# A change to a kernel

A Trainium2 kernel in raw Bass for eight cores. Each change is traced through the code before it is run; then its result is given, and at the end why.

## The inputs

From the reference program:

~~~python
kernel_name = 'mk_seq_preln_d1_jaxref_1024_80472a'
def setup_inputs(seed: int = 0):
    np.random.seed(seed)
    _w = jnp.asarray
    def _L0_attn_setup():
        import jax, jax.numpy as jnp
        import numpy as np
        B, S, D, H, DH, FF = (4, 4096, 1024, 16, 64, 4096)
        EPS = 1e-06
        def _layer_norm(x, g, b):
            m = jnp.mean(x, axis=-1, keepdims=True)
            v = jnp.mean(jnp.square(x - m), axis=-1, keepdims=True)
            return (x - m) * jax.lax.rsqrt(v + 1e-05) * g + b
        key = jax.random.key(seed)
        ks = jax.random.split(key, 8)
        s = 0.02
        return {'src': jax.random.normal(ks[0], (B, S, D), dtype=jnp.float32), 'Wq': jax.random.normal(ks[1], (D, H * DH), dtype=jnp.float32) * s, 'bq': jnp.zeros((H * DH,), jnp.float32), 'Wk': jax.random.normal(ks[2], (D, H * DH), dtype=jnp.float32) * s, 'bk': jnp.zeros((H * DH,), jnp.float32), 'Wv': jax.random.normal(ks[3], (D, H * DH), dtype=jnp.float32) * s, 'bv': jnp.zeros((H * DH,), jnp.float32), 'Wo': jax.random.normal(ks[4], (H * DH, D), dtype=jnp.float32) * s, 'bo': jnp.zeros((D,), jnp.float32), 'W1': jax.random.normal(ks[5], (D, FF), dtype=jnp.float32) * s, 'b1': jnp.zeros((FF,), jnp.float32), 'W2': jax.random.normal(ks[6], (FF, D), dtype=jnp.float32) * s, 'b2': jnp.zeros((D,), jnp.float32), 'g1': jnp.ones((D,), jnp.float32), 'be1': jnp.zeros((D,), jnp.float32), 'g2': jnp.ones((D,), jnp.float32), 'be2': jnp.zeros((D,), jnp.float32)}
    _L0_attn_in = _L0_attn_setup()
    def _L0_ffn_setup():
        import jax, jax.numpy as jnp
        import numpy as np
        R = 64
        key = jax.random.key(seed)
        k1, k2, k3 = jax.random.split(key, 3)
        B, S, D_IN, D_OUT = (8, 4096, 1024, 1024)
        x = jax.random.normal(k1, (B, S, D_IN), dtype=jnp.float32)
        weight = jax.random.normal(k2, (D_OUT, D_IN), dtype=jnp.float32) * (1.0 / np.sqrt(D_IN))
        disha = jax.random.normal(k3, (R, D_OUT), dtype=jnp.float32) * 0.01
        return {'x': x, 'weight': weight, 'disha': disha}
    _L0_ffn_in = _L0_ffn_setup()
    _d = {
        "L0_attn_src": _L0_attn_in["src"],
        "L0_attn_Wq": _L0_attn_in["Wq"],
        "L0_attn_bq": _L0_attn_in["bq"],
        "L0_attn_Wk": _L0_attn_in["Wk"],
        "L0_attn_bk": _L0_attn_in["bk"],
        "L0_attn_Wv": _L0_attn_in["Wv"],
        "L0_attn_bv": _L0_attn_in["bv"],
        "L0_attn_Wo": _L0_attn_in["Wo"],
        "L0_attn_bo": _L0_attn_in["bo"],
        "L0_attn_W1": _L0_attn_in["W1"],
        "L0_attn_b1": _L0_attn_in["b1"],
        "L0_attn_W2": _L0_attn_in["W2"],
        "L0_attn_b2": _L0_attn_in["b2"],
        "L0_attn_g1": _L0_attn_in["g1"],
        "L0_attn_be1": _L0_attn_in["be1"],
        "L0_attn_g2": _L0_attn_in["g2"],
        "L0_attn_be2": _L0_attn_in["be2"],
        "L0_ffn_weight": _L0_ffn_in["weight"],
        "L0_ffn_disha": _L0_ffn_in["disha"],
    }
    _x0 = _d["L0_attn_src"]
    _d["L0_attn_src"] = jax.random.normal(jax.random.fold_in(jax.random.key(seed), 1), (8, 4096, 1024), dtype=_x0.dtype)
    del _x0
    return _d
~~~

## The kernel

This version passes the check below. Parts that the changes do not touch are left out, as marked.

~~~python
import contextlib
import numpy as np
import ml_dtypes
import concourse.bass as bass
import concourse.mybir as mybir
from concourse.bass_utils import run_bass_kernel_spmd
F32 = mybir.dt.float32
BF16 = mybir.dt.bfloat16
U8 = mybir.dt.uint8
AF = mybir.ActivationFunctionType
ALU = mybir.AluOpType
S, D, P, T, H, DH, FF = 4096, 1024, 128, 32, 16, 64, 4096
NCH = D // P
NFCH = FF // P
NSUP = T // 2
LAG = 5
HALF = 512
EPS_LN = 1e-5
EPS_Z = 1e-6
BF = np.dtype(ml_dtypes.bfloat16)
def build_nc():
    nc = bass.Bass("TRN2", target_bir_lowering=False, dynamic_dma_scratch_size=2048)
    x_d = nc.dram_tensor("x", [S, D], F32, kind="ExternalInput").ap()
    wq_d = nc.dram_tensor("Wq", [D, D], F32, kind="ExternalInput").ap()
    wk_d = nc.dram_tensor("Wk", [D, D], F32, kind="ExternalInput").ap()
    wv_d = nc.dram_tensor("Wv", [D, D], F32, kind="ExternalInput").ap()
    wo_d = nc.dram_tensor("Wo", [D, D], F32, kind="ExternalInput").ap()
    w1_d = nc.dram_tensor("W1", [D, FF], F32, kind="ExternalInput").ap()
    w2_d = nc.dram_tensor("W2", [FF, D], F32, kind="ExternalInput").ap()
    wf_d = nc.dram_tensor("WfT", [D, D], F32, kind="ExternalInput").ap()
    dsh_d = nc.dram_tensor("disha2", [P, D], F32, kind="ExternalInput").ap()
    bqb_d = nc.dram_tensor("bqr", [P, D], F32, kind="ExternalInput").ap()
    bvc_d = nc.dram_tensor("bvc", [P, NCH], F32, kind="ExternalInput").ap()
    b1_d = nc.dram_tensor("b1c", [P, NFCH], F32, kind="ExternalInput").ap()
    bkb_d = nc.dram_tensor("bkr", [P, D], F32, kind="ExternalInput").ap()
    bob_d = nc.dram_tensor("bor", [P, D], F32, kind="ExternalInput").ap()
    b2b_d = nc.dram_tensor("b2r", [P, D], F32, kind="ExternalInput").ap()
    g1_d = nc.dram_tensor("g1r", [P, D], F32, kind="ExternalInput").ap()
    be1_d = nc.dram_tensor("be1r", [P, D], F32, kind="ExternalInput").ap()
    g2_d = nc.dram_tensor("g2r", [P, D], F32, kind="ExternalInput").ap()
    be2_d = nc.dram_tensor("be2r", [P, D], F32, kind="ExternalInput").ap()
    idb_d = nc.dram_tensor("identb", [P, P], BF16, kind="ExternalInput").ap()
    one_d = nc.dram_tensor("onesb", [P, P], BF16, kind="ExternalInput").ap()
    shr_d = nc.dram_tensor("shareb", [P, P], BF16, kind="ExternalInput").ap()
    out_d = nc.dram_tensor("out", [S, D], F32, kind="ExternalOutput").ap()
    q_d = nc.dram_tensor("q_s", [T, P, D], BF16, kind="Internal").ap()
    xb_d = nc.dram_tensor("xb_s", [T, P, D], F32, kind="Internal").ap()
    ARENA = 227072
    es = contextlib.ExitStack()
    with es:
        arena = es.enter_context(nc.sbuf_tensor("arena", [P, ARENA], U8))
        av = arena.ap()
        def VF(off, n):
            return av[:, off:off + 4 * n].bitcast(F32)
        def VB(off, n):
            return av[:, off:off + 2 * n].bitcast(BF16)
        def chunks(v):
            return v.rearrange("p (c s) -> p c s", c=NCH)
        w2_v = [VB(2048 * c, D) for c in range(NFCH)]
        REG = [65536 + 16384 * r for r in range(6)]
        w1_v = [chunks(VB(REG[j], NCH * D)) for j in range(4)]
        m_v = chunks(VB(REG[4], NCH * D))
        wf_v = chunks(VB(REG[5], NCH * D))
        wk_v = chunks(VB(REG[1], NCH * D))
        wv_v = chunks(VB(REG[4], NCH * D))
        wq_v = chunks(VB(REG[5], NCH * D))
        wo_v = chunks(VB(REG[2], NCH * D))
        W = 163840
# ... lines 69 to 129 left out
        psY = es.enter_context(nc.psum_tensor("psY", [P, 2048], F32))
        psH = es.enter_context(nc.psum_tensor("psH", [P, 1024], F32))
        psS = es.enter_context(nc.psum_tensor("psS", [P, 1024], F32))
        psK, psV = psY[:, 0:1024], psY[:, 1024:2048]
        ybank = [psY[:, 512 * k:512 * (k + 1)] for k in range(4)]
        hbank = [psH[:, 0:256], psH[:, 512:768]]
        sbank = [psS[:, 0:512], psS[:, 512:1024]]
        sbf = [psS.ap().bitcast(BF16)[:, 1024 * k:1024 * (k + 1)] for k in range(2)]
        hbf = [psH.ap().bitcast(BF16)[:, 1024 * k:1024 * (k + 1)] for k in range(2)]
        psT = sbf[1]
        def sema(name):
            return es.enter_context(nc.semaphore(name))
        s_id, s_const, s_rows = sema("id_in"), sema("const_in"), sema("rows_in")
        s_wk = [sema("wk_in%d" % w) for w in range(NCH)]
        s_wv = [sema("wv_in%d" % w) for w in range(NCH)]
        s_wq, s_wo = sema("wq_in"), sema("wo_in")
        s_w2, s_w2b, s_w1 = sema("w2_in"), sema("w2_in_last"), [sema("w1_in%d" % j) for j in range(4)]
        s_x = [sema("x_in%d" % k) for k in range(8)]
        s_x01, s_xeo, s_be2 = [sema("x0_out"), sema("x1_out")], sema("xe_out"), sema("be2_in")
        s_xbst = sema("xb_out")
        s_qst, s_qn = [sema("q_out0"), sema("q_out1")], [sema("q_in0"), sema("q_in1")]
        s_qt = [sema("qT0"), sema("qT1")]
        s_bq, s_g1, s_g2, s_bo, s_b2 = (sema("bq_in"), sema("g1_in"), sema("g2_in"),
                                        sema("bo_in"), sema("b2_in"))
        s_xs, s_xb = [sema("xs_in0"), sema("xs_in1")], sema("xb_in")
        s_wf, s_dsh = [sema("wf_in%d" % k) for k in range(3)], sema("dsh_in")
        s_out = [sema("out0"), sema("out1")]
        s_tr = [sema("srcT0"), sema("srcT1")]
        s_tx, s_tn = [sema("x1T0"), sema("x1T1")], [sema("nT0"), sema("nT1")]
        a_mem, a_bn, a_var, a_ln, a_rstd = (sema("a_mem"), sema("a_bn"), sema("a_var"),
                                            sema("a_ln"), sema("a_rstd"))
        a_src, a_tr, a_ev, a_k, a_v, a_z = (sema("a_src"), sema("a_tr"), sema("a_ev"),
                                            sema("a_k"), sema("a_v"), sema("a_z"))
        a_ke, a_kb, a_vb, a_kv, a_ks, a_xb = (sema("a_ke"), sema("a_kb"), sema("a_vb"),
                                              sema("a_kv"), sema("a_ks"), sema("a_xb"))
        a_q, a_qz, a_qe, a_qt = sema("a_q"), sema("a_qz"), sema("a_qe"), sema("a_qt")
        a_bq, a_bs, a_nmu, a_nma = sema("a_bq"), sema("a_bs"), sema("a_nmu"), sema("a_nma")
        f_hi, f_lo, f_kr, f_kc, f_kv, f_kvz = (
            sema("f_hi"), sema("f_lo"), sema("f_kr"), sema("f_kc"), sema("f_kv"), sema("f_kvz"))
        f_nm, f_m, f_me, f_md, f_pr, f_mem = (
            sema("f_nm"), sema("f_m"), sema("f_me"), sema("f_md"), sema("f_pr"), sema("f_mem"))
        b_h, b_g, b_y, b_yd = sema("b_h"), sema("b_g"), sema("b_y"), sema("b_yd")
        b_src, b_bo, b_at, b_t, b_bnt, b_mvt, b_rt = (sema("b_src"), sema("b_bo"), sema("b_at"),
                                                      sema("b_t"), sema("b_bnt"), sema("b_mvt"),
                                                      sema("b_rt"))
        b_gt, b_x1, b_x1b, b_b2, b_tx, b_xT = (sema("b_gt"), sema("b_x1"), sema("b_x1b"),
                                               sema("b_b2"), sema("b_tx"), sema("b_xT"))
        b_pr, b_den, b_de, b_rc, b_qh = (sema("b_pr"), sema("b_den"), sema("b_de"), sema("b_rc"),
                                         sema("b_qh"))
        b_qtr, b_qT = sema("b_qtr"), sema("b_qT")
        b_u, b_bnu, b_mvu, b_ru, b_gu, b_xa = (sema("b_u"), sema("b_bnu"), sema("b_mvu"),
                                               sema("b_ru"), sema("b_gu"), sema("b_xa"))
        b_bnx, b_mvx, b_rx, b_n, b_tn, b_nT, b_wf, b_o = (
            sema("b_bnx"), sema("b_mvx"), sema("b_rx"), sema("b_n"), sema("b_tn"), sema("b_nT"),
            sema("b_wf"), sema("b_o"))
        e_cen, e_tn, e_nT, s_oe = sema("e_cen"), sema("e_tn"), sema("e_nT"), sema("oe_out")
        b_ws, b_et, b_eu, b_ex = sema("b_ws"), sema("b_et"), sema("b_eu"), sema("b_ex")
        def home(j, sub):
            return slot[2 * (j % 3) + sub]
        def side(j):
            if j == NSUP - 1:
                return slot[2 * ((j + 1) % 3) + 1]
            return slot[2 * ((j + 2) % 3) + 1]
        def q_raw(j, sub):
            if j < 2:
                return slot[5].bitcast(BF16)[:, sub * D:(sub + 1) * D]
            return qf[1] if sub == 0 else home(j, 1).bitcast(BF16)[:, 0:D]
        def k_bank(t):
            return [psK, psV, psH.ap(), psK][t] if t < 4 else psK
        def v_bank(t):
            return [psV, psH.ap(), psK, psV, psK][t] if t < 5 else psV
        def eq(t):
            return eqj if t >= T - LAG else eqs
        def q_bank(t):
            return psV if t in (T - 4, T - 3, T - 1) else psS.ap()
        def q_val(t):
            return zfq if t < T - LAG else q_bank(t)
        def x_buf(t):
            return xe[t - 2] if 2 <= t < 8 else xbuf[t % 2]
        def x_sem(t):
            return s_x[t if t < 8 else t % 2]
        def x_done(eng, t):
            eng.wait_ge(x_sem(t), 16 if t < 8 else 16 * (t // 2 - 2))
        def k_buf(t):
            return kx[t - 2] if 2 <= t < 6 else kbf[t % 2]
        def z_buf(t):
            return zf1 if t in (1, 3, 5) else zf
        def e_buf(t):
            return ebf1 if t in (1, 3, 5) else ebf
        def k_free(eng, t, done):
            if t >= 8:
                eng.wait_ge(done, t - 1)
            elif t >= 6:
                eng.wait_ge(done, t - 5)
        def sync_a(sy):
            def x_load(t):
                if t >= 10:
                    sy.wait_ge(a_xb, t - 1)
                    sy.wait_ge(a_src, t - 1)
                elif t >= 8:
                    sy.wait_ge(s_x01[t - 8], 16)
                sy.dma_start(x_buf(t)[:, :], x_d[t * P:(t + 1) * P, :]).then_inc(x_sem(t), 16)
            def x_keep(t):
                sy.wait_ge(a_xb, t + 1)
                if t >= 8:
                    sy.dma_start(xb_d[t], xbst[:, :]).then_inc(s_xbst, 16)
                else:
                    sy.dma_start(xb_d[t], x_buf(t)[:, :]
                                 ).then_inc(s_x01[t] if t < 2 else s_xeo, 16)
            def src_turn(t):
                g, lo = t // 4, (t % 4) * P
                sy.wait_ge(a_src, t + 1)
                if t >= 8:
                    sy.wait_ge(a_q, t - 7)
                sy.dma_start_transpose(srcT[g % 2][:, :, lo:lo + P], srcbf[t % 2][:, :]
                                       ).then_inc(s_tr[t % 2], 16)
            x_load(0)
            sy.dma_start(identb[:, :], idb_d).then_inc(s_id, 16)
            x_load(1)
            x_load(2)
            sy.wait_ge(s_wk[4], 16)
            x_load(3)
            sy.dma_start(bk1b[:, :], bkb_d).then_inc(s_const, 16)
            x_load(4)
            x_load(5)
            sy.wait_ge(s_wv[5], 16)
            x_load(6)
            sy.dma_start(be2b[:, :], be2_d).then_inc(s_be2, 16)
            x_load(7)
            sy.dma_start(bq1b[:, :], bqb_d).then_inc(s_bq, 16)
            for dst, src in [(onesb, one_d), (b1c, b1_d), (bvc, bvc_d), (shareb, shr_d)]:
                sy.dma_start(dst[:, :], src).then_inc(s_rows, 16)
            x_keep(0)
            x_keep(1)
            src_turn(6)
            x_load(8)
            x_load(9)
            src_turn(7)
            for t in range(2, 6):
                x_keep(t)
            src_turn(8)
            x_keep(6)
            x_keep(7)
            for t in range(8, T):
                if t >= 9:
                    src_turn(t)
                x_keep(t)
                if t < T - 2:
                    x_load(t + 2)
        def pool_a(gp):
            def k_sum(t):
                gp.wait_ge(a_kb, t + 1)
                if t == 0:
                    gp.tensor_copy(kacc[:, :], kbf[0][:, :]).then_inc(a_ks, 1)
                else:
                    gp.wait_ge(a_ks, t)
                    gp.tensor_tensor(kacc[:, :], kacc[:, :], k_buf(t)[:, :],
                                     ALU.add).then_inc(a_ks, 1)
            def w2_load(c):
                gp.dma_start(w2_v[c][:, :], w2_d[c * P:(c + 1) * P, :]).then_inc(s_w2, 16)
            def w_load(t):
                if t == 20:
                    gp.wait_ge(s_xeo, 96)
                    gp.wait_ge(a_bs, 5)
                if t < 28:
                    w2_load(t - 6)
                if 8 <= t < 16:
                    w = t - 8
                    gp.dma_start(wo_v[:, w, :], wo_d[w * P:(w + 1) * P, :]).then_inc(s_wo, 16)
                elif 16 <= t < 24:
                    w = t - 16
                    gp.dma_start(w1_v[0][:, w, :],
                                 w1_d[w * P:(w + 1) * P, 0:D]).then_inc(s_w1[0], 16)
                elif 24 <= t < 29:
                    w2_load(t - 2)
            gp.wait_ge(s_x[0], 16)
            for w in range(NCH):
                gp.dma_start(wk_v[:, w, :], wk_d[w * P:(w + 1) * P, :]).then_inc(s_wk[w], 16)
            for w in range(NCH):
                gp.dma_start(wv_v[:, w, :], wv_d[w * P:(w + 1) * P, :]).then_inc(s_wv[w], 16)
            for w in range(NCH):
                gp.dma_start(wq_v[:, w, :], wq_d[w * P:(w + 1) * P, :]).then_inc(s_wq, 16)
            gp.wait_ge(a_kb, 4)
            for t in range(4):
                k_sum(t)
            for t in range(4, T - 2):
                k_sum(t)
                if t >= 6:
                    w_load(t)
            w2_load(27)
            w2_load(28)
        def q_exp(sc, t):
            if t < T - LAG:
                sc.wait_ge(a_qz, t + 1)
            else:
                sc.wait_ge(a_q, t + 1)
            if t >= 1:
                sc.wait_ge(a_qt, t)
            if t == T - LAG:
                sc.wait_ge(f_kr, 1)
            sc.activation(eq(t)[:, :], q_val(t), AF.Exp, bias=-1.0).then_inc(a_qe, 1)
        def q_store(eng, t):
            eng.wait_ge(a_qt, t + 1)
            eng.dma_start(q_d[t], qn[t % 2][:, :]).then_inc(s_qst[t % 2], 16)
        def act_a(sc):
            def rstd(t):
                sc.wait_ge(a_var, t + 1)
                sc.activation(r0c[:, t:t + 1], r0c[:, t:t + 1], AF.Ln, bias=EPS_LN).then_inc(a_ln, 1)
                sc.wait_ge(a_ln, t + 1)
                sc.activation(r0c[:, t:t + 1], r0c[:, t:t + 1], AF.Exp,
                              scale=-0.5).then_inc(a_rstd, 1)
            def k_exp(t):
                sc.wait_ge(a_z, t + 1)
                if t >= 6:
                    sc.wait_ge(a_kb, t)
                elif t >= 2:
                    sc.wait_ge(a_kb, t - 1)
                sc.activation(e_buf(t)[:, :], z_buf(t)[:, :], AF.Exp, bias=-1.0).then_inc(a_ke, 1)
            def v_out(t):
                sc.wait_ge(a_v, t + 1)
                if t >= 2:
                    sc.wait_ge(a_kv, t - 1)
                sc.activation(vbf[t % 2][:, :], v_bank(t), AF.Copy).then_inc(a_vb, 1)
            def evac(t):
                g, lo = t // 4, (t % 4) * P
                sc.wait_ge(a_tr, t + 1)
                sc.activation(srcT[g % 2][:, :, lo:lo + P], chunks(psT), AF.Copy).then_inc(a_ev, 1)
            def src_scaled(t):
                sc.wait_ge(a_nmu, t - 7)
                sc.wait_ge(a_rstd, t + 1)
                sc.activation(nma[t % 2][:, :], nmu[t % 2][:, :], AF.Identity,
                              scale=r0c[:, t:t + 1]).then_inc(a_nma, 1)
                sc.wait_ge(a_nma, t - 7)
                sc.wait_ge(s_tr[t % 2], 16 * (t // 2 - 3))
                sc.activation(srcbf[t % 2][:, :], x_buf(t)[:, :], AF.Identity,
                              bias=nma[t % 2][:, :], scale=r0c[:, t:t + 1]).then_inc(a_src, 1)
            sc.wait_ge(a_mem, 2)
            sc.activation(rx[0][:, :], ec[:, :], AF.Exp)
            for t in range(4):
                rstd(t)
                evac(t)
            for t in range(3):
                k_exp(t)
            rstd(4)
            k_exp(3)
            evac(4)
            rstd(5)
            k_exp(4)
            evac(5)
            k_exp(5)
            v_out(0)
            v_out(1)
            rstd(6)
            v_out(2)
            rstd(7)
            v_out(3)
            v_out(4)
            q_exp(sc, 0)
            v_out(5)
            rstd(8)
            src_scaled(8)
            q_store(sc, 0)
            for t in range(6, T):
                k_exp(t)
                q_exp(sc, t - LAG)
                if t == T - 1:
                    sc.wait_ge(f_nm, 1)
                    src_norm(sc, 0, 0)
                    src_norm(sc, 0, 1)
                v_out(t)
                if t + 3 < T:
                    rstd(t + 3)
                    src_scaled(t + 3)
                q_store(sc, t - LAG)
        def q_in(v, t):
            v.wait_ge(a_q, t + 1)
            if t == 0:
                v.wait_ge(a_bq, 1)
            else:
                v.wait_ge(a_qt, t)
            v.tensor_tensor(zfq[:, :], psS[:, :], bq1b[:, :], ALU.add).then_inc(a_qz, 1)
        def q_out(v, t):
            v.wait_ge(a_qe, t + 1)
            if t >= 2:
                v.wait_ge(s_qst[t % 2], 16 * (t // 2))
            elif t == 0:
                v.wait_ge(a_kb, 6)
            v.scalar_tensor_tensor(qn[t % 2][:, :], eq(t)[:, :], 1.0, q_val(t), ALU.min,
                                   ALU.max).then_inc(a_qt, 1)
        def bq_split(v, k):
            if k == 0:
                v.wait_ge(a_bq, 1)
                v.wait_ge(a_kv, 4)
                v.wait_ge(a_ks, 4)
                ii = v.tensor_copy(bqs[:, :], bq1b[:, :])
            elif k == 1:
                v.wait_ge(a_bs, 1)
                ii = v.tensor_tensor(bqt[:, :], bq1b[:, :], bqs[:, :], ALU.subtract)
            elif k == 2:
# ... lines 429 to 449 left out
        def dve_a(v):
            def stats(t):
                p = t % 2
                x_done(v, t)
                if t >= 2:
                    v.wait_ge(a_var, t - 1)
                v.bn_stats(bnst[p][:, 0, :], x_buf(t)[:, 0:512])
                v.bn_stats(bnst[p][:, 1, :], x_buf(t)[:, 512:1024]).then_inc(a_bn, 1)
                v.wait_ge(a_bn, t + 1)
                v.bn_aggr(mrc[:, :, t], bnst[p][:, :, :]).then_inc(a_var, 1)
                if t >= 8:
                    v.wait_ge(a_var, t + 1)
                    if t >= 10:
                        v.wait_ge(a_nma, t - 9)
                    v.tensor_scalar(nmu[p][:, :], m0c[:, t:t + 1], -1.0, None,
                                    ALU.mult).then_inc(a_nmu, 1)
            def norm(t):
                if t >= 2:
                    v.wait_ge(a_tr, t - 1)
                v.wait_ge(a_rstd, t + 1)
                v.tensor_scalar(srcbf[t % 2][:, :], x_buf(t)[:, :], m0c[:, t:t + 1],
                                r0c[:, t:t + 1], ALU.subtract, ALU.mult).then_inc(a_src, 1)
            def x_be2(t):
                if t == 0:
                    v.wait_ge(s_be2, 16)
                if t >= 9:
                    v.wait_ge(s_xbst, 16 * (t - 8))
                elif t < 8:
                    v.wait_ge(a_src, t + 1)
                v.tensor_tensor(xbst[:, :] if t >= 8 else x_buf(t)[:, :], x_buf(t)[:, :],
                                be2b[:, :], ALU.add).then_inc(a_xb, 1)
            def k_in(t):
                v.wait_ge(a_k, t + 1)
                if t >= 6:
                    v.wait_ge(a_kb, t)
                elif t >= 2:
                    v.wait_ge(a_kb, t - 1)
                elif t == 0:
                    v.wait_ge(a_mem, 4)
                v.tensor_tensor(z_buf(t)[:, :], k_bank(t), bk1b[:, :], ALU.add).then_inc(a_z, 1)
            def k_out(t):
                v.wait_ge(a_ke, t + 1)
                k_free(v, t, a_kv)
                k_free(v, t, a_ks)
                v.scalar_tensor_tensor(k_buf(t)[:, :], e_buf(t)[:, :], 1.0, z_buf(t)[:, :], ALU.min,
                                       ALU.max).then_inc(a_kb, 1)
            v.memset(ec[:, 0:1], EPS_LN).then_inc(a_mem, 1)
            v.memset(km1[:, 0:1], -1.0).then_inc(a_mem, 1)
            v.memset(mhc[:, 0:1], -0.5).then_inc(a_mem, 1)
            for t in range(4):
                stats(t)
                norm(t)
            v.wait_ge(s_const, 16)
            v.tensor_scalar(bk1b[:, :], bk1b[:, :], 1.0, None, ALU.add).then_inc(a_mem, 1)
            k_in(0)
            k_in(1)
            k_out(0)
            stats(4)
            k_in(2)
            norm(4)
            k_out(1)
            k_in(3)
            k_out(2)
            stats(5)
            norm(5)
            k_out(3)
            k_in(4)
            k_out(4)
            k_in(5)
            k_out(5)
            stats(6)
            norm(6)
            x_be2(0)
            x_be2(1)
            stats(7)
            norm(7)
            for t in range(2, 8):
                x_be2(t)
            v.wait_ge(s_bq, 16)
            v.tensor_scalar(bq1b[:, :], bq1b[:, :], 1.0, None, ALU.add).then_inc(a_bq, 1)
            q_in(v, 0)
            stats(8)
            q_out(v, 0)
            for t in range(6, T):
                k_in(t)
                if t < T - 2:
                    x_be2(t + 2)
                k_out(t)
                q_in(v, t - LAG)
                if t + 3 < T:
                    stats(t + 3)
                q_out(v, t - LAG)
                if 8 <= t < 13:
                    bq_split(v, t - 8)
                if t == T - 2:
                    last_prep(v)
        def q_half(te, t, nh):
            g, lo = t // 4, (t % 4) * P
            if t == 0 and nh == 0:
                te.wait_ge(s_wq, 16 * NCH)
                te.wait_ge(a_ev, 6)
            elif t <= T - LAG and nh == 0:
                te.wait_ge(a_qz, t)
            elif t == T - 4 and nh == 0:
                te.wait_ge(a_vb, T)
            elif t == T - 2 and nh == 0:
                te.wait_ge(b_qT, 2)
            elif t > T - 4 and nh == 0:
                te.wait_ge(a_qt, T - 3 if t == T - 3 else T - 2)
            late = t >= T - LAG
            if t == T - LAG and nh == 0:
                te.wait_ge(a_bs, 5)
            bank = q_bank(t)[:, nh * HALF:(nh + 1) * HALF]
            for w in range(NCH):
                ii = te.matmul(bank, srcT[g % 2][:, w, lo:lo + P],
                               wq_v[:, w, nh * HALF:(nh + 1) * HALF], start=(w == 0),
                               stop=(w == NCH - 1 and not late))
            if late:
                ii = te.matmul(bank, shareb[:, :], bqs[:, nh * HALF:(nh + 1) * HALF], start=False,
                               stop=True)
            if nh == 1:
                ii.then_inc(a_q, 1)
        def q_proj(te, t):
            q_half(te, t, 0)
            q_half(te, t, 1)
        def kv_sum(te, t):
            te.wait_ge(a_kb, t + 1)
            te.wait_ge(a_vb, t + 1)
            for c in range(NCH):
                ii = te.matmul(psH[:, c * P:(c + 1) * P], vbf[t % 2][:, c * P:(c + 1) * P],
                               k_buf(t)[:, c * P:(c + 1) * P],
                               start=(t == 0 and c in (0, 4)), stop=(t == T - 1 and c in (3, 7)))
            ii.then_inc(a_kv, 1)
        def pe_a(te):
            def src_tr(t):
                te.wait_ge(a_src, t + 1)
                if t >= 1:
                    te.wait_ge(a_ev, t)
                else:
                    te.wait_ge(s_id, 16)
                for c in range(NCH):
                    ii = te.transpose(psT[:, c * P:(c + 1) * P],
                                      srcbf[t % 2][:, c * P:(c + 1) * P], identb[:, :])
                ii.then_inc(a_tr, 1)
            def proj(t, ps, wgt, done):
                lo = (t % 4) * P
                for w in range(NCH):
                    for nh in range(2):
                        ii = te.matmul(ps[:, nh * 512:(nh + 1) * 512],
                                       srcT[(t // 4) % 2][:, w, lo:lo + P],
                                       wgt[:, w, nh * 512:(nh + 1) * 512],
                                       start=(w == 0), stop=(w == NCH - 1))
                ii.then_inc(done, 1)
            def part(t, w, ps, wgt, done):
                for nh in range(2):
                    ii = te.matmul(ps[:, nh * 512:(nh + 1) * 512],
                                   srcT[0][:, w, t * P:(t + 1) * P],
                                   wgt[:, w, nh * 512:(nh + 1) * 512],
                                   start=(w == 0), stop=(w == NCH - 1))
                if w == NCH - 1:
                    ii.then_inc(done, 1)
            def k_part(t, w):
                if w == 0:
                    te.wait_ge(a_ev, t + 1)
                part(t, w, k_bank(t), wk_v, a_k)
            def v_part(w):
                te.wait_ge(s_wv[w], 16)
                part(0, w, v_bank(0), wv_v, a_v)
                part(1, w, v_bank(1), wv_v, a_v)
            src_tr(0)
            for w in range(NCH):
                te.wait_ge(s_wk[w], 16)
                k_part(0, w)
                if w == 1:
                    src_tr(1)
                if w == 2:
                    for u in range(2):
                        k_part(1, u)
                if w >= 2:
                    k_part(1, w)
                if w == 3:
                    src_tr(2)
                if w == 4:
                    for u in range(4):
                        k_part(2, u)
                if w >= 4:
                    k_part(2, w)
            src_tr(3)
            te.wait_ge(a_ev, 4)
            te.wait_ge(a_z, 1)
            proj(3, k_bank(3), wk_v, a_k)
            te.wait_ge(a_z, 3)
            v_part(0)
            src_tr(4)
            v_part(1)
            te.wait_ge(a_ev, 5)
            te.wait_ge(a_z, 4)
            proj(4, psK, wk_v, a_k)
            v_part(2)
            v_part(3)
            src_tr(5)
            v_part(4)
            te.wait_ge(a_ev, 6)
            te.wait_ge(a_z, 5)
            proj(5, psK, wk_v, a_k)
            for w in range(5, NCH):
                v_part(w)
            te.wait_ge(a_z, 6)
            proj(2, v_bank(2), wv_v, a_v)
            te.wait_ge(a_vb, 2)
            kv_sum(te, 0)
            proj(3, v_bank(3), wv_v, a_v)
            kv_sum(te, 1)
            te.wait_ge(a_vb, 3)
            proj(4, v_bank(4), wv_v, a_v)
            kv_sum(te, 2)
            te.wait_ge(a_vb, 4)
            proj(5, v_bank(5), wv_v, a_v)
            kv_sum(te, 3)
            q_proj(te, 0)
            kv_sum(te, 4)
            for t in range(6, T):
                te.wait_ge(s_tr[t % 2], 16 * (t // 2 - 2))
                if t == 6:
                    te.wait_ge(a_vb, 5)
                te.wait_ge(a_z, t)
                proj(t, psK, wk_v, a_k)
                q_proj(te, t - LAG)
                te.wait_ge(a_vb, t)
                proj(t, psV, wv_v, a_v)
                kv_sum(te, t - 1)
        def x_in(sy, j, sub):
            sy.dma_start(home(j, sub)[:, :], x_d[(2 * j + sub) * P:(2 * j + sub + 1) * P, :]
                         ).then_inc(s_xs[sub], 16)
        def src_norm(sc, j, sub):
            t = 2 * j + sub
            sc.wait_ge(s_xs[sub], 16 * (j + 1))
            sc.activation(home(j, sub)[:, :], home(j, sub)[:, :], AF.Identity,
                          bias=nm0c[:, t:t + 1], scale=r0c[:, t:t + 1]).then_inc(b_src, 1)
        def bo_add(gp, j, sub):
            gp.wait_ge(b_src, 2 * j + sub + 1)
            gp.tensor_tensor(home(j, sub)[:, :], home(j, sub)[:, :], bob[:, :],
                             ALU.add).then_inc(b_bo, 1)
        def attn(te, j, sub, nh, bank):
            for c in range(NCH):
                if c == 0 and nh == 0 and j < 2:
                    te.wait_ge(b_qT, 2 * j + sub + 1)
                elif c == 0 and nh == 0:
                    te.wait_ge(s_qt[sub], 16 * (j - 1))
                ii = te.matmul(bank, qT[sub][:, c, :],
                               m_v[:, c, nh * HALF:(nh + 1) * HALF], start=(c == 0),
                               stop=(c == NCH - 1))
            ii.then_inc(b_at, 1)
        def t_add(v, j, sub, nh, bank):
            half = home(j, sub)[:, nh * HALF:(nh + 1) * HALF]
            v.wait_ge(b_at, 4 * j + 2 * sub + nh + 1)
            v.wait_ge(b_bo, 2 * j + sub + 1)
            v.tensor_tensor(half, bank, half, ALU.add).then_inc(b_t, 1)
        def t_stats(v, j, sub):
            n = 2 * j + sub + 1
            v.wait_ge(b_t, 2 * n)
            v.bn_stats(bnst[sub][:, 0, :], home(j, sub)[:, 0:512])
            v.bn_stats(bnst[sub][:, 1, :], home(j, sub)[:, 512:1024]).then_inc(b_bnt, 1)
            v.wait_ge(b_bnt, n)
            v.bn_aggr(mvt[sub][:, :], bnst[sub][:, :, :]).then_inc(b_mvt, 1)
        def t_rstd(gp, j, sub):
            gp.wait_ge(b_mvt, 2 * j + sub + 1)
            gp.tensor_scalar(rt[sub][:, :], mvt[sub][:, 1:2], EPS_LN, None,
                             ALU.add).then_inc(b_et, 1)
            gp.wait_ge(b_et, 2 * j + sub + 1)
            gp.tensor_tensor(rt[sub][:, :], rt[sub][:, :], mhc[:, :], ALU.pow).then_inc(b_rt, 1)
        def x1(v, j, sub):
            n, hm = 2 * j + sub + 1, home(j, sub)
            v.wait_ge(b_mvt, n)
            v.scalar_tensor_tensor(hm[:, :], hm[:, :], mvt[sub][:, 0:1], g1b[:, :], ALU.subtract,
                                   ALU.mult).then_inc(b_gt, 1)
            v.wait_ge(b_gt, n)
            v.wait_ge(b_rt, n)
            v.scalar_tensor_tensor(hm[:, :], hm[:, :], rt[sub][:, 0:1], be1b[:, :], ALU.mult,
                                   ALU.add).then_inc(b_x1, 1)
        def x1_cast(sc, j, sub):
            sc.wait_ge(b_x1, 2 * j + sub + 1)
            if j >= 2:
                if sub == 1:
                    sc.wait_ge(s_tx[0], 16 * (j - 1))
                else:
                    sc.wait_ge(s_tn[1], 16 * (j - 1))
            elif 2 * j + sub >= 1:
                sc.wait_ge(b_tx, 2 * j + sub)
            sc.activation(nb[:, :], home(j, sub)[:, :], AF.Copy).then_inc(b_x1b, 1)
        def b2_add(gp, j, sub):
            gp.wait_ge(b_x1b, 2 * j + sub + 1)
            gp.wait_ge(b_x1, 2 * j + sub + 1)
            gp.tensor_tensor(home(j, sub)[:, :], home(j, sub)[:, :], b2b[:, :],
                             ALU.add).then_inc(b_b2, 1)
        def x1_turn(sy, j, sub):
            sy.wait_ge(b_x1b, 2 * j + sub + 1)
            sy.wait_ge(b_h, NFCH * (j - 1))
            sy.dma_start_transpose(x1T[j % 2][:, :, sub * P:(sub + 1) * P], nb[:, :]
                                   ).then_inc(s_tx[sub], 16)
        def n_turn(sy, j, sub):
            sy.wait_ge(b_n, 2 * j + sub + 1)
            if 4 * j + 2 * sub > 0:
                sy.wait_ge(b_wf, 4 * j + 2 * sub)
            sy.dma_start_transpose(nT[:, :, :], nb[:, :]).then_inc(s_tn[sub], 16)
        def x1_tr(te, j, sub, bank):
            te.wait_ge(b_x1b, 2 * j + sub + 1)
            for c in range(NCH):
                ii = te.transpose(bank[:, c * P:(c + 1) * P], nb[:, c * P:(c + 1) * P],
                                  identb[:, :])
            ii.then_inc(b_tx, 1)
        def x1_out(sc, j, sub, bank):
            sc.wait_ge(b_tx, 2 * j + sub + 1)
            if j == 1:
                sc.wait_ge(b_qh, 4)
            sc.activation(x1T[j % 2][:, :, sub * P:(sub + 1) * P], chunks(bank),
                          AF.Copy).then_inc(b_xT, 1)
        def q_load(sy, j, sub):
            sy.dma_start(q_raw(j, sub)[:, :], q_d[2 * j + sub]).then_inc(s_qn[sub], 16)
        def q_turn(sy, j, sub):
            sy.wait_ge(b_qh, 2 * j + sub + 1)
            if sub == 1:
                sy.wait_ge(s_qt[0], 16 * (j - 1))
            sy.dma_start_transpose(qT[sub][:, :, :], q_raw(j, sub)[:, :]).then_inc(s_qt[sub], 16)
        def q_tr(te, j, sub):
            te.wait_ge(b_qh, 2 * j + sub + 1)
            if sub == 0:
                te.wait_ge(a_qt, T - 4 if j == 0 else T - 1)
            for c in range(NCH):
                ii = te.transpose(sbf[sub][:, c * P:(c + 1) * P],
                                  q_raw(j, sub)[:, c * P:(c + 1) * P], identb[:, :])
            ii.then_inc(b_qtr, 1)
        def q_tr_out(sc, j, sub):
            sc.wait_ge(b_qtr, 2 * j + sub + 1)
            if j == 1:
                sc.wait_ge(b_at, 2 * sub + 2)
            sc.activation(qT[sub][:, :, :], chunks(sbf[sub]), AF.Copy).then_inc(b_qT, 1)
        def q_den(v, j, sub, k, n, prod):
            v.tensor_reduce(zh[sub][:, k:k + n], prod.rearrange("p (h d) -> p h d", d=DH),
                            mybir.AxisListType.X, ALU.add).then_inc(b_den, 1)
# ... lines 790 to 832 left out
        def xb_in(sy, j, sub):
            sy.dma_start(side(j)[:, :], xb_d[2 * j + sub]).then_inc(s_xb, 16)
        def u_add(v, j, k):
            half = home(j, k // 2)[:, (k % 2) * HALF:(k % 2 + 1) * HALF]
            v.wait_ge(b_yd, 4 * j + k + 1)
            v.wait_ge(b_b2, 2 * j + k // 2 + 1)
            v.tensor_tensor(half, ybank[k], half, ALU.add).then_inc(b_u, 1)
        def u_stats(v, j, sub):
            n = 2 * j + sub + 1
            v.wait_ge(b_u, 2 * n)
            v.bn_stats(bnst[2 + sub][:, 0, :], home(j, sub)[:, 0:512])
            v.bn_stats(bnst[2 + sub][:, 1, :], home(j, sub)[:, 512:1024]).then_inc(b_bnu, 1)
            v.wait_ge(b_bnu, n)
            v.bn_aggr(mvu[sub][:, :], bnst[2 + sub][:, :, :]).then_inc(b_mvu, 1)
        def u_rstd(gp, j, sub):
            gp.wait_ge(b_mvu, 2 * j + sub + 1)
            gp.tensor_scalar(ru[sub][:, :], mvu[sub][:, 1:2], EPS_LN, None,
                             ALU.add).then_inc(b_eu, 1)
            gp.wait_ge(b_eu, 2 * j + sub + 1)
            gp.tensor_tensor(ru[sub][:, :], ru[sub][:, :], mhc[:, :], ALU.pow).then_inc(b_ru, 1)
        def u_gain(v, j, sub):
            hm = home(j, sub)
            if j == 0 and sub == 0:
                v.wait_ge(s_g2, 16)
            v.wait_ge(b_mvu, 2 * j + sub + 1)
            v.scalar_tensor_tensor(hm[:, :], hm[:, :], mvu[sub][:, 0:1], g2b[:, :], ALU.subtract,
                                   ALU.mult).then_inc(b_gu, 1)
# ... lines 860 to 871 left out
        def x_rstd(gp, j, sub):
            gp.wait_ge(b_mvx, 2 * j + sub + 1)
            gp.tensor_scalar(rx[sub][:, :], mvx[sub][:, 1:2], EPS_LN, None,
                             ALU.add).then_inc(b_ex, 1)
            gp.wait_ge(b_ex, 2 * j + sub + 1)
            gp.tensor_tensor(rx[sub][:, :], rx[sub][:, :], mhc[:, :], ALU.pow).then_inc(b_rx, 1)
# ... lines 878 to 888 left out
        def final(te, j, sub, nh, bank):
            te.wait_ge(s_tn[sub], 16 * (j + 1))
            for c in range(NCH):
                ii = te.matmul(bank, nT[:, c, :], wf_v[:, c, nh * HALF:(nh + 1) * HALF],
                               start=(c == 0), stop=(c == NCH - 1))
            ii.then_inc(b_wf, 1)
        def o_add(v, j, sub, nh, bank):
            half = home(j, sub)[:, nh * HALF:(nh + 1) * HALF]
            v.wait_ge(b_wf, 4 * j + 2 * sub + nh + 1)
            v.tensor_tensor(half, bank, half, ALU.add).then_inc(b_o, 1)
        def o_store(sy, j, sub):
            t = 2 * j + sub
            sy.wait_ge(b_o, 2 * t + 2)
            sy.dma_start(out_d[t * P:(t + 1) * P, :], home(j, sub)[:, :]).then_inc(s_out[sub], 16)
        mpair = [psH.ap(), psK]
        zring = [slot[4][:, 0:HALF], slot[4][:, HALF:D], nTf]
        M_DVE = [5, 7]
        M_ACT = [c for c in range(NCH) if c not in M_DVE]
        def m_done(eng, c):
            if c in M_ACT:
                eng.wait_ge(f_me, M_ACT.index(c) + 1)
            else:
                eng.wait_ge(f_md, M_DVE.index(c) + 1)
        def wf_in(sy, h):
            c, lo = h // 2, HALF * (h % 2)
            sy.dma_start(zring[h % 3], wf_d[c * P:(c + 1) * P, lo:lo + HALF]
                         ).then_inc(s_wf[h % 3], 16)
# ... lines 916 to 947 left out
        def pool_f(gp):
            gp.dma_start(bob[:, :], bob_d).then_inc(s_bo, 16)
            gp.wait_ge(a_k, T)
            for w in range(NCH):
                gp.dma_start(w1_v[1][:, w, :],
# ... lines 953 to 957 left out
            gp.wait_ge(s_xbst, 16 * (T - 8))
            gp.wait_ge(a_z, T)
            for sub in range(2):
                gp.wait_ge(s_qn[sub], 16)
# ... lines 962 to 967 left out
        def act_f(sc):
            def m_out(c):
                sc.wait_ge(f_m, c + 1)
                sc.activation(m_v[:, c, :], mpair[c % 2], AF.Copy).then_inc(f_me, 1)
            def rstd_0(sub):
                n = sub + 1
                sc.wait_ge(b_mvt, n)
                sc.activation(rt[sub][:, :], mvt[sub][:, 1:2], AF.Ln, bias=EPS_LN).then_inc(b_et, 1)
                sc.wait_ge(b_et, n)
                sc.activation(rt[sub][:, :], rt[sub][:, :], AF.Exp, scale=-0.5).then_inc(b_rt, 1)
            sc.wait_ge(f_kr, 1)
            sc.activation(ksr[:, :], psK, AF.Copy).then_inc(f_kc, 1)
            q_exp(sc, T - 5)
            for c in range(4):
# ... lines 982 to 997 left out
        def dve_f(v):
            def m_out(c):
                v.wait_ge(f_m, c + 1)
                v.tensor_copy(m_v[:, c, :], mpair[c % 2]).then_inc(f_md, 1)
            kvp, kzp, ztmp, ksp = chunks(psH), chunks(kvz), chunks(zf), chunks(psK)
            v.wait_ge(s_rows, 64)
            v.wait_ge(f_kc, 1)
# ... lines 1005 to 1027 left out
            v.wait_ge(s_g1, 32)
            t_add(v, 0, 0, 0, psH[:, 0:HALF])
            t_add(v, 0, 0, 1, psH[:, HALF:D])
            t_stats(v, 0, 0)
            t_add(v, 0, 1, 0, ybank[0])
# ... lines 1033 to 1048 left out
        def pe_f(te):
# ... lines 1050 to 1062 left out
            def attn_00(nh):
                if nh == 0:
                    te.wait_ge(b_qT, 1)
                    m_done(te, NCH - 2)
                    m_done(te, NCH - 1)
                for c in range(NCH):
                    ii = te.matmul(psH[:, nh * HALF:(nh + 1) * HALF], qT[0][:, c, :],
                                   m_v[:, c, nh * HALF:(nh + 1) * HALF],
                                   start=(c == 0), stop=(c == NCH - 1))
                ii.then_inc(b_at, 1)
            sums = (kahi, kalo, kbf[0], kbf[1])
            te.wait_ge(f_lo, 1)
            te.wait_ge(s_rows, 64)
            te.wait_ge(a_z, T)
            te.wait_ge(a_kb, T - 1)
            for part in sums:
                if part is kbf[1]:
                    te.wait_ge(a_kb, T)
                for nh in range(2):
                    ii = te.matmul(psK[:, nh * 512:(nh + 1) * 512], onesb[:, :],
                                   part[:, nh * 512:(nh + 1) * 512], start=(part is kahi),
                                   stop=(part is kbf[1]))
            ii.then_inc(f_kr, 1)
            kv_sum(te, T - 1)
            q_proj(te, T - 5)
            m_proj(0)
# ... lines 1089 to 1162 left out
            def w_sum(h):
                c, lo = h // 2, HALF * (h % 2)
                gp.wait_ge(s_wf[h % 3], 16 * (h // 3 + 1))
                if h == 0:
                    gp.wait_ge(s_dsh, 16)
                gp.tensor_tensor(wf_v[:, c, lo:lo + HALF], zring[h % 3], dsh2[:, lo:lo + HALF],
                                 ALU.add).then_inc(b_ws, 1)
# ... lines 1170 to 1217 left out
        LAST = NSUP - 1
        EARLY = NFCH - len(hL)
        def h_buf(n):
            c = n - NFCH * LAST
            return hL[c - EARLY] if c >= EARLY else hT[n % 3]
        def y_done(n):
            return n + 1 - (n + 1) // NFCH
        def act_b(sc, i):
            pre, post, far = i + 1 < NSUP, i >= 1, i + 2 < NSUP
# ... lines 1227 to 1317 left out
        def pe_b(te, i):
            pre, post, far = i + 1 < NSUP, i >= 1, i + 2 < NSUP
            for c in range(NFCH):
# ... lines 1321 to 1383 left out
                if c == 24 and not post:
                    te.wait_ge(b_t, 8)
                    x1_tr(te, 1, 1, sbf[1])
        eF = [[psH[:, 0:512], psH[:, 512:1024]], [ybank[0], ybank[1]]]
        def sync_e(sy):
            sy.wait_ge(b_xa, 2 * LAST + 1)
# ... lines 1390 to 1402 left out
        def pool_e(gp):
            for sub in range(2):
                x_rstd(gp, LAST, sub)
        def act_e(sc):
            def rstd(sub):
                n = 2 * LAST + sub + 1
                sc.wait_ge(b_mvu, n)
                sc.activation(ru[sub][:, :], mvu[sub][:, 1:2], AF.Ln, bias=EPS_LN).then_inc(b_eu, 1)
                sc.wait_ge(b_eu, n)
                sc.activation(ru[sub][:, :], ru[sub][:, :], AF.Exp, scale=-0.5).then_inc(b_ru, 1)
            sc.wait_ge(b_x1, 2 * LAST + 1)
            sc.activation(rt[0][:, :], ec[:, :], AF.Exp)
            rstd(0)
            for sub in range(2):
                if sub == 1:
                    rstd(1)
                for nh in range(2):
                    sc.wait_ge(e_tn, 2 * sub + nh + 1)
# ... lines 1421 to 1427 left out
            def sums(sub):
                n, hm = 2 * LAST + sub + 1, home(LAST, sub)
                for nh in range(2):
                    u_add(v, LAST, 2 * sub + nh)
                    v.wait_ge(b_u, 4 * LAST + 2 * sub + nh + 1)
                    ii = v.bn_stats(bnst[2 + sub][:, nh, :], hm[:, nh * HALF:(nh + 1) * HALF])
                ii.then_inc(b_bnu, 1)
                v.wait_ge(b_bnu, n)
                v.bn_aggr(mvu[sub][:, :], bnst[2 + sub][:, :, :]).then_inc(b_mvu, 1)
            def centre(sub):
                v.wait_ge(b_mvx, 2 * LAST + sub + 1)
                if sub == 0:
                    v.wait_ge(s_tn[1], 16 * LAST)
                for nh in range(2):
                    v.tensor_scalar(nbL[sub][:, nh * HALF:(nh + 1) * HALF],
                                    home(LAST, sub)[:, nh * HALF:(nh + 1) * HALF],
                                    mvx[sub][:, 0:1], None, ALU.subtract).then_inc(e_cen, 1)
            def scaled(sub):
                for nh in range(2):
                    half = home(LAST, sub)[:, nh * HALF:(nh + 1) * HALF]
                    v.wait_ge(b_wf, 4 * LAST - 2 + 4 * sub + nh + 1)
                    if nh == 0:
                        v.wait_ge(b_rx, 2 * LAST + sub + 1)
                    v.scalar_tensor_tensor(half, eF[sub][nh], rx[sub][:, 0:1], half, ALU.mult,
                                           ALU.add).then_inc(b_o, 1)
# ... lines 1453 to 1501 left out
        with nc.Block("main", no_gpsimd_drain=True) as blk:
            @blk.sync
            def _(sy):
                sync_a(sy)
                sync_f(sy)
                for i in range(NSUP):
                    sync_b(sy, i)
                sync_e(sy)
            @blk.gpsimd
            def _(gp):
                pool_a(gp)
                pool_f(gp)
                for i in range(NSUP):
                    pool_b(gp, i)
                pool_e(gp)
            @blk.scalar
            def _(sc):
                act_a(sc)
                act_f(sc)
                for i in range(NSUP):
                    act_b(sc, i)
                act_e(sc)
            @blk.vector
            def _(v):
                dve_a(v)
                dve_f(v)
                for i in range(NSUP):
                    dve_b(v, i)
                dve_e(v)
            @blk.tensor
            def _(te):
                pe_a(te)
                pe_f(te)
                for i in range(NSUP):
                    pe_b(te, i)
                pe_e(te)
    return nc
def kernel(**inputs):
    x = np.asarray(inputs["L0_attn_src"], dtype=np.float32)
    B = x.shape[0]
    w = {k: np.asarray(v, dtype=np.float32) for k, v in inputs.items()}
    def rows(name):
        return np.ascontiguousarray(np.broadcast_to(w[name], (P, D)))
    def cols(name, n):
        return np.ascontiguousarray(w[name].reshape(n, P).T)
    shared = {
        "Wq": w["L0_attn_Wq"], "Wk": w["L0_attn_Wk"], "Wv": w["L0_attn_Wv"],
# ... lines 1549 to 1567 left out
    out = np.stack([np.asarray(r["out"]) for r in res.results], axis=0)
    return out.astype(np.float32)
~~~

## The check

Each version is built for the chip and then run in the instruction-level simulator with its race detector on. The run must end, and the outputs must be finite and agree with the reference within bounds. A version can fail by a data race, a semaphore race, a deadlock, NaN or inf, wrong values, a read of memory that it has not written, or a refusal by the build. The simulator fills memory that was never written with NaN and refuses most reads of bytes that still belong to an earlier tile. The race detector takes semaphore waits and drains, with what follows from them, as order. Queue order serves between TensorE's matmuls and transposes, except in the row-tile case below; on another engine it does not order a compute instruction's write after an earlier compute instruction's read, whatever the distance. It also counts as data races, when nothing orders them, two engines on one PSUM bank and 32-partition quadrant, reads included; two matmuls from different row tiles of one tiling mode into one bank and quadrant; and two Pool instructions in which different Q7 cores both read or both write the same 16 partitions, the cores being counted from each operand's start partition. A wait on an engine's compute instruction covers its earlier compute instructions. Most reads of SBUF or PSUM bytes last written under another tensor's name are refused, padding included.

## Change 1, to the kernel above

~~~diff
--- before.py
+++ after.py
@@ -195,9 +195,9 @@
                 return slot[5].bitcast(BF16)[:, sub * D:(sub + 1) * D]
             return qf[1] if sub == 0 else home(j, 1).bitcast(BF16)[:, 0:D]
         def k_bank(t):
-            return [psK, psV, psH.ap(), psK][t] if t < 4 else psK
+            return [psK, psV, psH.ap()][t % 3] if t < 6 else psK
         def v_bank(t):
-            return [psV, psH.ap(), psK, psV, psK][t] if t < 5 else psV
+            return [psK, psV][t % 2] if t < 6 else psV
         def eq(t):
             return eqj if t >= T - LAG else eqs
         def q_bank(t):
@@ -252,10 +252,10 @@
             sy.dma_start(bk1b[:, :], bkb_d).then_inc(s_const, 16)
             x_load(4)
             x_load(5)
-            sy.wait_ge(s_wv[5], 16)
+            sy.wait_ge(s_wv[3], 16)
             x_load(6)
+            x_load(7)
             sy.dma_start(be2b[:, :], be2_d).then_inc(s_be2, 16)
-            x_load(7)
             sy.dma_start(bq1b[:, :], bqb_d).then_inc(s_bq, 16)
             for dst, src in [(onesb, one_d), (b1c, b1_d), (bvc, bvc_d), (shareb, shr_d)]:
                 sy.dma_start(dst[:, :], src).then_inc(s_rows, 16)
@@ -302,9 +302,9 @@
                                  w1_d[w * P:(w + 1) * P, 0:D]).then_inc(s_w1[0], 16)
                 elif 24 <= t < 29:
                     w2_load(t - 2)
-            gp.wait_ge(s_x[0], 16)
             for w in range(NCH):
                 gp.dma_start(wk_v[:, w, :], wk_d[w * P:(w + 1) * P, :]).then_inc(s_wk[w], 16)
+            gp.wait_ge(s_x[4], 16)
             for w in range(NCH):
                 gp.dma_start(wv_v[:, w, :], wv_d[w * P:(w + 1) * P, :]).then_inc(s_wv[w], 16)
             for w in range(NCH):
@@ -365,18 +365,22 @@
                               bias=nma[t % 2][:, :], scale=r0c[:, t:t + 1]).then_inc(a_src, 1)
             sc.wait_ge(a_mem, 2)
             sc.activation(rx[0][:, :], ec[:, :], AF.Exp)
-            for t in range(4):
-                rstd(t)
-                evac(t)
-            for t in range(3):
+            rstd(0)
+            evac(0)
+            rstd(1)
+            rstd(2)
+            evac(1)
+            evac(2)
+            rstd(3)
+            evac(3)
+            rstd(4)
+            k_exp(0)
+            evac(4)
+            k_exp(1)
+            rstd(5)
+            evac(5)
+            for t in range(2, 6):
                 k_exp(t)
-            rstd(4)
-            k_exp(3)
-            evac(4)
-            rstd(5)
-            k_exp(4)
-            evac(5)
-            k_exp(5)
             v_out(0)
             v_out(1)
             rstd(6)
@@ -502,20 +506,20 @@
             v.wait_ge(s_const, 16)
             v.tensor_scalar(bk1b[:, :], bk1b[:, :], 1.0, None, ALU.add).then_inc(a_mem, 1)
             k_in(0)
+            stats(4)
             k_in(1)
+            norm(4)
+            stats(5)
+            k_in(2)
+            norm(5)
             k_out(0)
-            stats(4)
-            k_in(2)
-            norm(4)
             k_out(1)
             k_in(3)
             k_out(2)
-            stats(5)
-            norm(5)
+            k_in(4)
             k_out(3)
-            k_in(4)
+            k_in(5)
             k_out(4)
-            k_in(5)
             k_out(5)
             stats(6)
             norm(6)
@@ -612,10 +616,6 @@
                 if w == 0:
                     te.wait_ge(a_ev, t + 1)
                 part(t, w, k_bank(t), wk_v, a_k)
-            def v_part(w):
-                te.wait_ge(s_wv[w], 16)
-                part(0, w, v_bank(0), wv_v, a_v)
-                part(1, w, v_bank(1), wv_v, a_v)
             src_tr(0)
             for w in range(NCH):
                 te.wait_ge(s_wk[w], 16)
@@ -634,38 +634,22 @@
                         k_part(2, u)
                 if w >= 4:
                     k_part(2, w)
-            src_tr(3)
-            te.wait_ge(a_ev, 4)
-            te.wait_ge(a_z, 1)
-            proj(3, k_bank(3), wk_v, a_k)
-            te.wait_ge(a_z, 3)
-            v_part(0)
-            src_tr(4)
-            v_part(1)
-            te.wait_ge(a_ev, 5)
-            te.wait_ge(a_z, 4)
-            proj(4, psK, wk_v, a_k)
-            v_part(2)
-            v_part(3)
-            src_tr(5)
-            v_part(4)
-            te.wait_ge(a_ev, 6)
-            te.wait_ge(a_z, 5)
-            proj(5, psK, wk_v, a_k)
-            for w in range(5, NCH):
-                v_part(w)
+            for t in range(3, 6):
+                src_tr(t)
+                te.wait_ge(a_ev, t + 1)
+                te.wait_ge(a_z, t - 2)
+                proj(t, k_bank(t), wk_v, a_k)
+            for w in range(NCH):
+                te.wait_ge(s_wv[w], 16)
+                for t in range(2):
+                    if w == 0:
+                        te.wait_ge(a_z, t + 4)
+                    part(t, w, v_bank(t), wv_v, a_v)
             te.wait_ge(a_z, 6)
-            proj(2, v_bank(2), wv_v, a_v)
-            te.wait_ge(a_vb, 2)
-            kv_sum(te, 0)
-            proj(3, v_bank(3), wv_v, a_v)
-            kv_sum(te, 1)
-            te.wait_ge(a_vb, 3)
-            proj(4, v_bank(4), wv_v, a_v)
-            kv_sum(te, 2)
-            te.wait_ge(a_vb, 4)
-            proj(5, v_bank(5), wv_v, a_v)
-            kv_sum(te, 3)
+            for t in range(2, 6):
+                te.wait_ge(a_vb, t - 1)
+                proj(t, v_bank(t), wv_v, a_v)
+                kv_sum(te, t - 2)
             q_proj(te, 0)
             kv_sum(te, 4)
             for t in range(6, T):
~~~

### Trace

1. The hunks, in order.
 - `k_bank`: K tiles 0..5 now rotate psK, psV, psH, psK, psV, psH.
 - `v_bank`: V tiles 0..5 alternate psK, psV.
 - `sync_a`: the wait on `s_wv[5]` becomes `s_wv[3]`, and `x_load(7)` moves ahead of the `be2b` load.
 - `pool_a`: the wait on `s_x[0]` before the wk loads goes. A wait on `s_x[4]` appears before the wv loads.
 - `act_a`: rstd, evac and k_exp for tiles 0..5 are reordered (r0c, srcT, ebf/ebf1; `a_ln`, `a_rstd`, `a_ev`, `a_ke`).
 - `dve_a`: stats, norm, k_in and k_out for tiles 0..5 are reordered (bnst, srcbf, zf/zf1; `a_var`, `a_src`, `a_z`, `a_kb`).
 - `pe_a`: `v_part` is removed, K3..K5 run in a loop, the V parts follow, and then V2..V5 alternate with kv_sum.

2. K banks against PE waits. The loop has `te.wait_ge(a_z, t - 2)` before `proj(t, k_bank(t), ...)`. For t=3, a_z≥1 means k_in(0) has read psK. For t=4, a_z≥2 frees psV. For t=5, a_z≥3 frees psH. Each new K tile therefore waits for the reader of its own bank pair. psT is `sbf[1]`, in psS, and is not among these. The bank rotation is ordered.

3. V banks. At w=0, `te.wait_ge(a_z, t + 4)` gives a_z≥4 before V0 into psK (last K user K3) and a_z≥5 before V1 into psV (K4). Then a_z≥6 frees psH from K5 before kv_sum writes it. In the loop, `te.wait_ge(a_vb, t - 1)` at t=2 is a_vb≥1: v_out(0) has read psK before V2. At t=5 it is a_vb≥4: v_out(3) has read psV. At t=6 the kept wait a_vb≥5 covers V4 in psK, and the later a_vb≥6 covers V5 in psV. The removed `v_part` carried only its `s_wv[w]` wait, which the new loop repeats. Also removed was a_vb≥2 before kv_sum(0), which writes psH: V1 was in psH before the change and is now in psV, and for its `vbf` operand kv_sum itself waits for `a_vb, t + 1`. Nothing is left open here.

4. Loads. Can the new `gp.wait_ge(s_x[4], 16)` cycle with Sync? Sync issues x_load(4) after `s_wk[4]`, and Pool issues all eight wk loads before its wait. So x_load(4) is reached. Sync then waits on `s_wv[3]`, which follows from Pool passing s_x[4]. There is no cycle. Dropping `s_x[0]` removes only a delay before wk, because `wk_v` has no writer before it in the printed lines. The arena layout of some tensors is in the left-out lines 69 to 129.

5. ACT order against DVE and PE, tiles 0..3. rstd(1) needs a_var≥2, which comes from stats(1), after norm(0), which needs only rstd(0). rstd(2) needs stats(2), after norm(1), which needs rstd(1). evac(1) needs a_tr≥2: src_tr(1) waits a_src≥2 and a_ev≥1, both met. evac(2) needs src_tr(2): a_src≥3 from norm(2) (a_tr≥1, a_rstd≥3) and a_ev≥2. rstd(3) and evac(3) follow the same way, with norm(3) wanting a_tr≥2 and a_rstd≥4. All of these advance.

6. ACT beyond that. rstd(4) needs a_var≥5. DVE reaches stats(4) after k_in(0), which needs a_k≥1 from K0 in the wk loop and a_mem≥4. a_mem has three memsets plus the `bk1b` update, which makes 4. So rstd(4) runs, and then k_exp(0) on a_z≥1.

7. DVE order, run by hand after norm(3): k_in(0), stats(4), k_in(1), norm(4), stats(5), k_in(2), norm(5), k_out(0), k_out(1), k_in(3), k_out(2), and so on. k_in(1) has t=1, so only a_k≥2 is asked, and K1 supplies it. norm(4) wants a_tr≥3 and a_rstd≥5, both reached by step 6. stats(5) wants a_var≥4, and its x tile is loaded.

8. Does k_in(2) find its wait met? The unchanged body reads:
 `elif t >= 2:`
 `v.wait_ge(a_kb, t - 1)`
 For t=2 that is a_kb≥1. In the printed lines the only increment of a_kb is in k_out: `v.scalar_tensor_tensor(k_buf(t)[:, :], ...).then_inc(a_kb, 1)`, on this same Vector queue. Before the change, k_out(0) stood ahead of k_in(2). Now it stands two calls behind it. The Trainium skill's PSUM page states that the VectorE queue is strict FIFO, so k_out(0) cannot pass the blocked wait. When DVE arrives at k_in(2), a_kb is 0.

9. Could another engine raise a_kb? `kv_sum`, `k_sum`, `k_exp` and `k_in` only wait on it. The left-out bq_split and last_prep are called on Vector after this point, so they cannot release it. The wait never passes.

10. What stops around it: norm(5) is never issued, so a_src stays at 5. PE blocks at src_tr(5) on a_src≥6 after K4. ACT finishes k_exp(0), evac(4), k_exp(1) and rstd(5), because a_var reaches 6 from stats(5), and then blocks in evac(5) on a_tr≥6. Pool, after its loads, waits for a_kb≥4. Sync blocks in x_keep(0), whose a_xb increment comes from a later Vector call. Every engine is held, with DVE waiting on its own later instruction.

11. k_in(3) looks similar. It waits a_kb≥2, and k_out(0) and k_out(1) stand before it. k_in(4) wants a_kb≥3 after k_out(2), and k_in(5) wants a_kb≥4 after k_out(3). These three agree, so only k_in(2) is misplaced. The wait is not idle either: z_buf(0) and z_buf(2) are both `zf`, and k_out(0) reads `zf`.

12. Is a race met before the stop? Up to there, the writes to srcbf[0] by norm(4) wait a_tr≥3, bnst reuse waits on a_var, and the K banks are covered by step 2. Nothing found precedes the hang, which is certain on every schedule. The forecast is a deadlock at k_in(2) on Vector.

Verdict before the run: it deadlocks (chance of passing: 2 in 100).

### Result

The version deadlocked.

~~~text
DeadlockException: Deadlock detected!
simulate(): machine quiescent with 5 timeline(s) still parked — deadlock:
  Core 0: DVE waits for an instruction of its own.
  Core 0: DVE is stuck at I-4009 (EventSemaphore, just before kernel.py:493): a_kb (Sem178) is 0 and must be >= 1. DVE I-4015 (TensorScalarPtr, kernel.py:498) would add 1, but comes 6 instructions after this wait, on the same engine; 31 more instructions would add to it.
  Core 0: PL is stuck at I-850 (EventSemaphore, just before kernel.py:283): a_kb (Sem178) is 0 and must be >= 4. DVE I-4015 (TensorScalarPtr, kernel.py:498) would add 1, but comes 6 instructions after I-4009, where DVE is stuck; 31 more instructions would add to it.
  Core 0: ACT is stuck at I-1634 (EventSemaphore, just before kernel.py:356): a_tr (Sem172) is 5 and must be >= 6. PE I-6779 (Matmult, kernel.py:595) would add 1, but comes 9 instructions after I-6770, where PE is stuck.
  Core 0: SP is stuck at I-63 (EventSemaphore, just before kernel.py:237): a_xb (Sem182) is 0 and must be >= 1. DVE I-4046 (TensorTensor, kernel.py:483) would add 1, but comes 37 instructions after I-4009, where DVE is stuck; 31 more instructions would add to it.
  Core 0: PE is stuck at I-6770 (EventSemaphore, just before kernel.py:595): a_src (Sem171) is 5 and must be >= 6. DVE I-4013 (TensorScalarPtr, kernel.py:474) would add 1, but comes 4 instructions after I-4009, where DVE is stuck; 26 more instructions would add to it.
~~~

## Trying a fix

Step 8 found this: DVE parks at I-4009, where k_in(2) needs a_kb at least 1 while it is 0, and I-4015, k_out(0), comes 6 instructions later on the same engine. The repair puts k_out(0) before k_in(2), keeping the wait because both use `zf`.

~~~diff
--- before.py
+++ after.py
@@ -511,7 +511,7 @@
             norm(4)
             stats(5)
+            k_out(0)
             k_in(2)
             norm(5)
-            k_out(0)
             k_out(1)
             k_in(3)
~~~

k_out(0) needs a_ke at least 1. k_exp(0) supplies it after rstd(4), whose stats(4) and k_in(0) stand earlier on Vector, so no new cycle appears. Then norm(5) releases src_tr(5), evac(5) and k_exp(2), and the later a_kb waits follow their k_out calls. The rotated banks and the V and kv_sum chain also trace through. The remaining risk is a hazard in the left-out layout that the hang hid, which seems small. Chance of passing: 90 in 100.

The patched version passed the check.

The run confirms that one moved call ends the deadlock, with no race or wrong value reported. The patched version was not run on a chip. It cures the fault: the wait stays, and no wait is added. It gives up only the place of `k_in(2)` and `norm(5)` ahead of `k_out(0)`, so both now stand behind that call's wait on `a_ke`. The other hunks passed together; none was tested alone.

## Why change 1 failed

The deciding rule is that an engine which takes its instructions in order cannot be released by an increment that stands behind its own wait. It comes from the code and the message. Before the change, `k_out(0)` stood ahead of `k_in(2)`, which protected these lines. The Trainium skill's PSUM page calls the VectorE queue strict FIFO, so a chip would hang on the same wait (not run).

The trace in hindsight. Step 8 decided it, step 9 excluded any other source, and step 10 named the stop of all five engines as the message gives them. Steps 4 and 9 mention left-out lines without resting the finding on them, and the later place of `bq_split` and `last_prep` is borne out by their printed calls. The patched version settles, for the simulator, the open points on the bank rotation, the `s_x[4]` wait and the reordered ACT calls, since it keeps them all.

To carry over. When calls on one in-order queue are reordered, check each semaphore wait in a moved or overtaken call against the increments issued by that same queue. Where no other engine or DMA can bring the semaphore to the count, enough of those increments to reach it must still stand ahead of the wait.
